# GRU step: the fp32 product of update gate and candidate moves to GpSimd, with the candidate tanh kept in SBUF

A Trainium2 kernel in raw Bass, reviewed for correctness before it was run.

## The reference

~~~python
import numpy as np
import jax
import jax.numpy as jnp
def _softmax(x, axis=-1):
    return jax.nn.softmax(x, axis=axis)
def _gelu(x):
    return jax.nn.gelu(x, approximate=True)
def _silu(x):
    return jax.nn.silu(x)
def _sigmoid(x):
    return jax.nn.sigmoid(x)
def _layernorm(x, axis=-1, eps=1e-05):
    m = jnp.mean(x, axis=axis, keepdims=True)
    v = jnp.var(x, axis=axis, keepdims=True)
    return (x - m) / jnp.sqrt(v + eps)
def _scatter_add(tgt, idx, src, axis=0):
    return tgt.at[idx].add(src)
def _segment_sum(src, seg, n):
    return jax.ops.segment_sum(src, seg, n)
kernel_name = 'mk_cond_resid_d2_seqx_r2_6880ef'
def setup_inputs(seed: int=0):
    np.random.seed(seed)
    _w = jnp.asarray
    def _rec_inputs():
        import jax
        import jax.numpy as jnp
        _rk = jax.random.key(seed)
        x = -0.000125 + 0.9999 * jax.random.normal(jax.random.fold_in(_rk, 1), (2, 2048, 512), jnp.float32)
        _lenS = 2048 - jax.random.randint(jax.random.fold_in(_rk, 7), (2,), 0, max(1, 2048 // 4) + 1, jnp.int32)
        _lenS2 = 2048 - jax.random.randint(jax.random.fold_in(_rk, 8), (2,), 0, max(1, 2048 // 4) + 1, jnp.int32)
        cond_1024 = 0.00782532 + 1.00527 * jax.random.normal(jax.random.fold_in(_rk, 11), (2, 512), jnp.float32)
        return (x, cond_1024)
    x, cond_1024 = _rec_inputs()
    def _L0_cond_setup():
        import jax, jax.numpy as jnp
        import numpy as np
        INV_SQRT2 = 0.7071067811865476
        key = jax.random.key(seed)
        k1, k2, k3, k4 = jax.random.split(key, 4)
        B, N, d = (8, 2048, 512)
        scale = 1.0 / np.sqrt(d)
        return {'v': jax.random.normal(k1, (B, N, d), dtype=jnp.float32), 'q_pool': jax.random.normal(k2, (B, d), dtype=jnp.float32), 'W1': jax.random.normal(k3, (d, d), dtype=jnp.float32) * scale, 'b1': jnp.zeros((d,), dtype=jnp.float32), 'W2': jax.random.normal(k4, (d, d), dtype=jnp.float32) * scale, 'b2': jnp.zeros((d,), dtype=jnp.float32)}
    _L0_cond_all = _L0_cond_setup()
    _L0_cond_in = {k: v for k, v in _L0_cond_all.items() if k in ('W1', 'b1', 'W2', 'b2')}
    del _L0_cond_all
    def _L1_cond_setup():
        import jax, jax.numpy as jnp
        import numpy as np
        B, T, D_IN, V_IN, E = (64, 128, 512, 512, 512)
        key = jax.random.key(seed)
        ks = jax.random.split(key, 16)
        s = 0.01
        return {'video': jax.random.normal(ks[0], (B, V_IN), jnp.float32), 'seq': jax.random.normal(ks[1], (B, T, D_IN), jnp.float32), 'W_z': jax.random.normal(ks[2], (D_IN, E), jnp.float32) * s, 'U_z': jax.random.normal(ks[3], (E, E), jnp.float32) * s, 'C_z': jax.random.normal(ks[4], (V_IN, E), jnp.float32) * s, 'b_z': jnp.zeros((E,), jnp.float32), 'W_r': jax.random.normal(ks[5], (D_IN, E), jnp.float32) * s, 'U_r': jax.random.normal(ks[6], (E, E), jnp.float32) * s, 'C_r': jax.random.normal(ks[7], (V_IN, E), jnp.float32) * s, 'b_r': jnp.zeros((E,), jnp.float32), 'W': jax.random.normal(ks[8], (D_IN, E), jnp.float32) * s, 'U': jax.random.normal(ks[9], (E, E), jnp.float32) * s, 'C': jax.random.normal(ks[10], (V_IN, E), jnp.float32) * s, 'b': jnp.zeros((E,), jnp.float32)}
    _L1_cond_all = _L1_cond_setup()
    _L1_cond_in = {k: v for k, v in _L1_cond_all.items() if k in ('W_z', 'U_z', 'C_z', 'b_z', 'W_r', 'U_r', 'C_r', 'b_r', 'W', 'U', 'C', 'b')}
    del _L1_cond_all
    return {'x': x, 'cond_1024': cond_1024, 'L0_cond_W1': _L0_cond_in['W1'], 'L0_cond_b1': _L0_cond_in['b1'], 'L0_cond_W2': _L0_cond_in['W2'], 'L0_cond_b2': _L0_cond_in['b2'], 'L1_cond_W_z': _L1_cond_in['W_z'], 'L1_cond_U_z': _L1_cond_in['U_z'], 'L1_cond_C_z': _L1_cond_in['C_z'], 'L1_cond_b_z': _L1_cond_in['b_z'], 'L1_cond_W_r': _L1_cond_in['W_r'], 'L1_cond_U_r': _L1_cond_in['U_r'], 'L1_cond_C_r': _L1_cond_in['C_r'], 'L1_cond_b_r': _L1_cond_in['b_r'], 'L1_cond_W': _L1_cond_in['W'], 'L1_cond_U': _L1_cond_in['U'], 'L1_cond_C': _L1_cond_in['C'], 'L1_cond_b': _L1_cond_in['b']}
def reference(x, cond_1024, L0_cond_W1, L0_cond_b1, L0_cond_W2, L0_cond_b2, L1_cond_W_z, L1_cond_U_z, L1_cond_C_z, L1_cond_b_z, L1_cond_W_r, L1_cond_U_r, L1_cond_C_r, L1_cond_b_r, L1_cond_W, L1_cond_U, L1_cond_C, L1_cond_b):
    import jax
    import jax.numpy as jnp
    def _L0_cond_ref(v, q_pool, W1, b1, W2, b2):
        import jax, jax.numpy as jnp
        import numpy as np
        INV_SQRT2 = 0.7071067811865476
        B, N, d = v.shape
        h = jax.nn.silu(q_pool @ W1.T + b1)
        gate = jax.nn.sigmoid(h @ W2.T + b2)[:, None, :]
        levels = int(np.log2(N))
        a = v
        details = []
        for _ in range(levels):
            e, o = (a[:, 0::2], a[:, 1::2])
            details.append((e - o) * INV_SQRT2)
            a = (e + o) * INV_SQRT2
        a = a * gate
        for dc in reversed(details):
            dc = dc * gate
            e = (a + dc) * INV_SQRT2
            o = (a - dc) * INV_SQRT2
            n = e.shape[1]
            a = jnp.stack([e, o], axis=2).reshape(B, 2 * n, d)
        return v + a
    def _L1_cond_ref(video, seq, W_z, U_z, C_z, b_z, W_r, U_r, C_r, b_r, W, U, C, b):
        import jax, jax.numpy as jnp
        import numpy as np
        B, T, D_IN, V_IN, E = (64, 128, 512, 512, 512)
        vz = video @ C_z + b_z
        vr = video @ C_r + b_r
        vh = video @ C + b
        xz = jnp.einsum('btd,de->bte', seq, W_z)
        xr = jnp.einsum('btd,de->bte', seq, W_r)
        xh = jnp.einsum('btd,de->bte', seq, W)
        def step(h, xs):
            xzt, xrt, xht = xs
            z = jax.nn.sigmoid(xzt + h @ U_z + vz)
            r = jax.nn.sigmoid(xrt + h @ U_r + vr)
            hh = jnp.tanh(xht + r * h @ U + vh)
            h_new = (1.0 - z) * h + z * hh
            return (h_new, h_new)
        h0 = jnp.zeros((seq.shape[0], U.shape[0]), seq.dtype)
        xs = (jnp.swapaxes(xz, 0, 1), jnp.swapaxes(xr, 0, 1), jnp.swapaxes(xh, 0, 1))
        _, out_t = jax.lax.scan(step, h0, xs)
        return jnp.swapaxes(out_t, 0, 1)
    x = x + _L0_cond_ref(x, cond_1024, L0_cond_W1, L0_cond_b1, L0_cond_W2, L0_cond_b2)
    x = x + _L1_cond_ref(cond_1024, x, L1_cond_W_z, L1_cond_U_z, L1_cond_C_z, L1_cond_b_z, L1_cond_W_r, L1_cond_U_r, L1_cond_C_r, L1_cond_b_r, L1_cond_W, L1_cond_U, L1_cond_C, L1_cond_b)
    return x
_drawn_inputs = setup_inputs
def setup_inputs(seed=0):
    import zlib
    import numpy as np
    out = dict(_drawn_inputs(seed))
    spreads = {'L0_cond_b1': (0.0, 0.8),
     'L0_cond_b2': (0.0, 0.8),
     'L1_cond_b_z': (0.0, 0.8),
     'L1_cond_b_r': (0.0, 2.0),
     'L1_cond_b': (0.0, 0.285)}
    factors = {'L1_cond_U_z': 8.0,
     'L1_cond_C_z': 5.675,
     'L1_cond_W_r': 8.0,
     'L1_cond_U_r': 44.177,
     'L1_cond_C_r': 8.0,
     'L1_cond_U': 5.69}
    for name, (base, spread) in spreads.items():
        noise = np.random.default_rng([zlib.crc32(name.encode()), seed]).standard_normal(out[name].shape)
        drawn = base * np.exp(spread * noise) if base else spread * noise
        out[name] = jnp.asarray(drawn.astype(out[name].dtype))
    for name, factor in factors.items():
        out[name] = (out[name] * factor).astype(out[name].dtype)
    return out
~~~

## The kernel before

This version passed the check below.

~~~python
from contextlib import ExitStack
import concourse.bass as bass
from concourse import mybir
ALU = mybir.AluOpType
ACT = mybir.ActivationFunctionType
F32 = mybir.dt.float32
F16 = mybir.dt.float16
I32 = mybir.dt.int32
AX_X = mybir.AxisListType.X
RMAX = bass.bass_isa.ReduceOp.max
P = 128
R, Z, H = 0, 1, 2
H_SCALE = 2.0 ** 13
EXP_MASK = 0x7F800000
def gru_kernel(nc, x, cond, W1, b1, W2, b2, W_z, U_z, C_z, b_z, W_r, U_r, C_r, b_r, W, U, C, b, out):
    B, T, D = x.shape
    K = D // P
    S = K * B
    HC = K // 2
    HS = S // 2
    TB = P // B
    NB = T // TB
    G = 3
    GM = G * K
    PARTS = 2
    ADDENDS = (2 * PARTS + 1, 2 * PARTS + 1, PARTS + 1)
    KEEP, NEW = 0, PARTS
    BODY = TB // GM
    TURN = TB - GM * BODY
    assert BODY > K and TURN >= 3
    with ExitStack() as ctx:
        def sb(name, shape, dt=F32):
            return ctx.enter_context(nc.sbuf_tensor(name, shape, dt))
        def psum(name):
            return ctx.enter_context(nc.psum_tensor(name, [P, 512], F32))
        ident = sb("ident", [P, P])
        w_in = sb("w_in", [P, GM, K, P])
        w_stage = sb("w_stage", [P, K, P])
        u_raw = sb("u_raw", [P, G, K, D])
        u_part = sb("u_part", [P, G, PARTS, K, D], F16)
        c_in = sb("c_in", [P, G, K, D])
        mlp_w = sb("mlp_w", [P, 2, K, D])
        mlp_wT = sb("mlp_wT", [P, 2, K, D])
        condT = sb("condT", [P, K, B])
        bias_in = sb("bias_in", [P, 5, K])
        mlp_pre = sb("mlp_pre", [P, 2, S])
        mlp_tanh = sb("mlp_tanh", [P, 2, S])
        mlp_sig = sb("mlp_sig", [P, 2, S])
        hidden = sb("hidden", [P, S])
        gate2 = sb("gate2", [P, S])
        v_raw = sb("v_raw", [P, G, S])
        v_bias = sb("v_bias", [P, GM, B])
        u_max = sb("u_max", [P, G])
        u_all = sb("u_all", [P, G])
        u_lim = sb("u_lim", [P, G])
        u_pow = sb("u_pow", [P, G])
        u_inv = sb("u_inv", [P, G])
        u_scale = sb("u_scale", [P, G])
        pre_scale = sb("pre_scale", [P, G])
        tanh_scale = sb("tanh_scale", [P, G])
        x_tok = sb("x_tok", [P, D])
        y_next = sb("y_next", [P, S, TB])
        y_cur = sb("y_cur", [P, S, TB])
        xp = sb("xp", [P, GM, 2 * TB, B])
        hist = sb("hist", [P, 2 * TB, S])
        oT = sb("oT", [P, S, TB])
        o_tok = sb("o_tok", [P, D])
        h_cur = sb("h_cur", [P, S])
        h_part = sb("h_part", [P, K, 2 * PARTS, B], F16)
        rh = sb("rh", [P, S])
        rh_part = sb("rh_part", [P, K, PARTS, B], F16)
        th_z = sb("th_z", [P, S])
        z_keep = sb("z_keep", [P, S])
        keep = sb("keep", [P, S])
        z_mul = sb("z_mul", [P, S])
        zn = sb("zn", [P, S])
        ps_z, ps_x, ps_o, ps_p = (psum(f"ps_{n}") for n in ("z", "x", "o", "p"))
        pair_r, pair_h = (ctx.enter_context(nc.psum_tensor(f"pair_{n}", [P, 2, 512], F32)) for n in "rh")
        ps_r, ps_h = ([pair[:, hf, :] for hf in range(2)] for pair in (pair_r, pair_h))
        SUM, TANH = 64, 96
        def cols(bank, g, m0, m1):
            a = ADDENDS[g]
            return bank[:, a * B * m0:a * B * m1].rearrange("p (m a b) -> p m a b", a=a, b=B)
        names = ("ld_misc ld_mlp ld_u ld_c ld_w ident_zero ident_ok "
                 "mlp_tr mlp_ev mlp1_mm mlp1_pre mlp1_th mlp1_sig mlp1_h mlp2_mm mlp2_pre mlp2_th mlp2_sig gate_ok "
                 "v_mm v_raw_ok v_ok umax_ok uall_ok upow scale_ok uhi u_ok w_ok "
                 "x_in x_tr y_ok y_copied proj0_mm proj0_ok wst_in proj_mm o_sum o_tr o_ev out_st "
                 "seed0 h0_ready r0_mm r1_mm z_mm z_keep h_ok h0_mm h1_mm r0_sum r1_sum z_sum h0_sum h1_sum r0_th r1_th z_th h0_th h1_th "
                 "rh32_0 rh32_1 rh0 rh1 keep_ok zn0 zn1 hs0 hs1 copied")
        s = {n: ctx.enter_context(nc.semaphore("s_" + n)) for n in names.split()}
        block = ctx.enter_context(nc.Block())
        chunked = lambda w: w.rearrange("(c p) n -> p c n", p=P)
        kb = lambda a: a.rearrange("p (k b) -> p k b", b=B)
        UG, WG, CG = (U_r, U_z, U), (W_r, W_z, W), (C_r, C_z, C)
        half = (slice(0, HS), slice(HS, S))
        BYTES = 16 * B
        @block.sync
        def _(sp):
            xb = [x[bb].rearrange("(n t) d -> n t d", t=TB) for bb in range(B)]
            ob = [out[bb].rearrange("(n t) d -> n t d", t=TB) for bb in range(B)]
            def load_x(n):
                for bb in range(B):
                    sp.dma_start(x_tok[bb * TB:(bb + 1) * TB, :], xb[bb][n]).then_inc(s["x_in"], 16)
            def store_out(n):
                for bb in range(B):
                    sp.dma_start(ob[bb][n], o_tok[bb * TB:(bb + 1) * TB, :]).then_inc(s["out_st"], 16)
            for n, w in enumerate((W1, W2)):
                sp.dma_start(mlp_w[:, n], chunked(w)).then_inc(s["ld_mlp"], 16)
            for k in range(K):
                sp.dma_start(condT[:, k, :], cond[:, k * P:(k + 1) * P].rearrange("b p -> p b"),
                             allow_slow_non_contiguous=True).then_inc(s["ld_misc"], 16)
            for n, v in enumerate((b1, b2, b_r, b_z, b)):
                sp.dma_start(bias_in[:, n, :], v.rearrange("(c p) -> p c", p=P),
                             allow_slow_non_contiguous=True).then_inc(s["ld_misc"], 16)
            load_x(0)
            for n, w in enumerate(UG):
                sp.dma_start(u_raw[:, n], chunked(w)).then_inc(s["ld_u"], 16)
            for n, w in enumerate(WG):
                for m in range(K):
                    sp.dma_start(w_in[:, n * K + m], chunked(w)[:, :, m * P:(m + 1) * P]).then_inc(s["ld_w"], 16)
            for n, w in enumerate(CG):
                sp.dma_start(c_in[:, n], chunked(w)).then_inc(s["ld_c"], 16)
            sp.wait_ge(s["x_tr"], 1)
            load_x(1)
            sp.wait_ge(s["w_ok"], G)
            with sp.Fori(0, NB) as n:
                sp.wait_ge(s["x_tr"], sp.snap(n + 2))
                load_x(sp.snap((n + 2) % NB))
                sp.wait_ge(s["o_ev"], sp.snap(n + 1))
                store_out(sp.snap((n + (NB - 1)) % NB))
                with sp.Fori(0, GM) as i:
                    sp.wait_ge(s["proj_mm"], sp.snap(n * GM + i + 1))
                    sp.dma_start(w_stage[:, :, :], w_in[:, i]).then_inc(s["wst_in"], 16)
            sp.wait_ge(s["o_ev"], NB + 1)
            store_out(NB - 1)
            sp.wait_ge(s["x_in"], BYTES * (NB + 2))
            sp.wait_ge(s["out_st"], BYTES * (NB + 2))
        @block.gpsimd
        def _(pool):
            nc.gpsimd.memset(ident[:, :], 0.0).then_inc(s["ident_zero"], 1)
            pool.wait_ge(s["ident_zero"], 1)
            nc.gpsimd.affine_select(out=ident[:, :], in_=ident[:, :], compare_op=ALU.not_equal, fill=1.0,
                                    base=0, pattern=[[-1, P]], channel_multiplier=1).then_inc(s["ident_ok"], 1)
            nc.gpsimd.memset(h_cur[:, :], 0.0)
            nc.gpsimd.memset(hist[:, TB:2 * TB, :], 0.0)
            nc.gpsimd.memset(y_cur[:, :, :], 0.0)
            nc.gpsimd.memset(h_part[:, 0:HC], 0.0).then_inc(s["hs0"], 1)
            nc.gpsimd.memset(h_part[:, HC:K], 0.0).then_inc(s["hs1"], 1)
            nc.gpsimd.memset(xp[:, :, TB:2 * TB, :], 0.0).then_inc(s["h0_ready"], 1)
            pool.wait_ge(s["umax_ok"], G)
            nc.gpsimd.partition_all_reduce(u_all[:, :], u_max[:, :], P, RMAX).then_inc(s["uall_ok"], 1)
        @block.tensor
        def _(pe):
            pe.wait_ge(s["ident_ok"], 1)
            def transpose_block(bank, src):
                for c in range(K):
                    last = nc.tensor.transpose(bank[:, c * P:(c + 1) * P], src(c), ident[:, :])
                return last
            pe.wait_ge(s["ld_mlp"], 16 * 2)
            for n in range(2):
                for ki in range(K):
                    i = n * K + ki
                    if i >= 2:
                        pe.wait_ge(s["mlp_ev"], i - 1)
                    transpose_block((ps_x, ps_p)[i % 2],
                                    lambda c: mlp_w[:, n, c, ki * P:(ki + 1) * P]).then_inc(s["mlp_tr"], 1)
            pe.wait_ge(s["ld_misc"], 16 * (5 + K))
            pe.wait_ge(s["mlp_ev"], 2 * K)
            def small_product(bank, col, weight, rhs):
                for m in range(K):
                    for k in range(K):
                        last = nc.tensor.matmul(bank[:, col + m * B:col + (m + 1) * B], weight[:, k, m * P:(m + 1) * P],
                                                rhs[:, k, :], start=(k == 0), stop=(k == K - 1))
                return last
            small_product(ps_o, 0, mlp_wT[:, 0], condT).then_inc(s["mlp1_mm"], 1)
            pe.wait_ge(s["mlp1_h"], 1)
            small_product(ps_o, 0, mlp_wT[:, 1], kb(hidden[:, :])).then_inc(s["mlp2_mm"], 1)
            pe.wait_ge(s["x_in"], BYTES)
            transpose_block(ps_x, lambda c: x_tok[:, c * P:(c + 1) * P]).then_inc(s["x_tr"], 1)
            def projection(bank, col, weight, k):
                return nc.tensor.matmul(bank[:, col:col + P], weight[:, k, :],
                                        y_next[:, k * B:(k + 1) * B, :].rearrange("p b t -> p (b t)"),
                                        start=(k == 0), stop=(k == K - 1))
            pe.wait_ge(s["w_ok"], G)
            pe.wait_ge(s["y_ok"], 1)
            pe.wait_ge(s["gate_ok"], 1)
            for g, bank in enumerate((ps_x, ps_o, ps_p)):
                for m in range(K):
                    for k in range(K):
                        last = projection(bank, m * P, w_in[:, g * K + m], k)
                last.then_inc(s["proj0_mm"], 1)
            pe.wait_ge(s["ld_c"], 16 * G)
            for g in range(G):
                last = small_product(ps_z, g * S, c_in[:, g], condT)
            last.then_inc(s["v_mm"], 1)
            pe.wait_ge(s["u_ok"], G)
            pe.wait_ge(s["seed0"], G)
            pe.wait_ge(s["h0_ready"], 1)
            def tile_product(bank, m, g, gm, k, parts, first):
                for part in range(PARTS):
                    last = nc.tensor.matmul(cols(bank, g, m, m + 1)[:, 0, 0:ADDENDS[g] - 1, :].rearrange("p a b -> p (a b)"),
                                            u_part[:, g, part, k, gm * P:(gm + 1) * P],
                                            parts[:, k, :, :].rearrange("p a b -> p (a b)"),
                                            start=first and part == 0, stop=False, skip_group_check=True)
                return last
            def steps(t0, count, proj=None, turn=None):
                for u in range(count):
                    t1 = pe.snap(t0 + (u + 1))
                    for kh in range(2):
                        pe.wait_ge(s[f"hs{kh}"], t1)
                        for mh in range(2):
                            for m in range(HC):
                                for k in range(kh * HC, (kh + 1) * HC):
                                    last = tile_product(ps_r[mh], m, R, mh * HC + m, k, h_part, k == 0 and m == 0)
                            if kh == 1:
                                last.then_inc(s[f"r{mh}_mm"], 1)
                    for m in range(K):
                        for k in range(K):
                            last = tile_product(ps_z, m, Z, m, k, h_part, k == 0 and m == 0)
                    last.then_inc(s["z_mm"], 1)
                    for mh in range(2):
                        for kh in range(2):
                            if mh == 0:
                                pe.wait_ge(s[f"rh{kh}"], t1)
                            for m in range(HC):
                                for k in range(kh * HC, (kh + 1) * HC):
                                    last = tile_product(ps_h[mh], m, H, mh * HC + m, k, rh_part, k == 0 and m == 0)
                        last.then_inc(s[f"h{mh}_mm"], 1)
                    if proj is not None:
                        if u == 0:
                            pe.wait_ge(s["wst_in"], proj[0])
                            pe.wait_ge(s["y_ok"], proj[1])
                        if u < K:
                            last = projection(ps_p, 0, w_stage, u)
                        if u == K - 1:
                            last.then_inc(s["proj_mm"], 1)
                    if turn is not None and u == 0:
                        pe.wait_ge(s["x_in"], turn[0])
                        transpose_block(ps_x, lambda c: x_tok[:, c * P:(c + 1) * P]).then_inc(s["x_tr"], 1)
                    if turn is not None and u == 1:
                        put_out(turn[1])
            def put_out(nb):
                pe.wait_ge(s["o_sum"], nb)
                transpose_block(ps_o, lambda c: oT[:, c * B:(c + 1) * B, :].rearrange("p b t -> p (b t)"))\
                    .then_inc(s["o_tr"], 1)
            with pe.Fori(0, NB) as n:
                nb = pe.snap(n + 1)
                steps(pe.snap(n * TB), TURN, turn=(pe.snap(n * BYTES + 2 * BYTES), nb))
                y_count = pe.snap(n + 2)
                with pe.Fori(0, GM) as i:
                    steps(pe.snap(n * TB + i * BODY + TURN), BODY, proj=(pe.snap((n * GM + i + 1) * 16), y_count))
            put_out(NB + 1)
        @block.scalar
        def _(act):
            A = nc.scalar.activation
            act.sem_inc(s["out_st"], BYTES)
            for n, nm in enumerate(("mlp1", "mlp2")):
                act.wait_ge(s[nm + "_pre"], 1)
                A(mlp_tanh[:, n, :], mlp_pre[:, n, :], ACT.Tanh, scale=0.5).then_inc(s[nm + "_th"], 1)
            act.wait_ge(s["scale_ok"], 1)
            for g in range(G):
                A(u_part[:, g, 0], u_raw[:, g], ACT.Copy, scale=u_scale[:, g:g + 1]).then_inc(s["uhi"], 1)
            def seed(banks, g, at):
                src = xp[:, g * K:(g + 1) * K, at, :]
                if g == Z:
                    return A(cols(banks, Z, 0, K)[:, :, ADDENDS[Z] - 1, :], src, ACT.Copy)
                a = ADDENDS[g]
                to = banks[:, :, 0:a * HS].rearrange("p h (m a b) -> p h m a b", a=a, b=B)
                return A(to[:, :, :, a - 1, :], src.rearrange("p (h m) b -> p h m b", h=2), ACT.Copy)
            act.wait_ge(s["h0_ready"], 1)
            act.wait_ge(s["proj0_ok"], 2 * G)
            for g, banks in ((R, pair_r), (Z, ps_z), (H, pair_h)):
                seed(banks, g, 0).then_inc(s["seed0"], 1)
            scale_reg = [act.alloc_register(f"tanh_scale_{g}") for g in range(G)]
            for g in range(G):
                act.reg_load(scale_reg[g], tanh_scale[0:1, g:g + 1].bitcast(I32))
            def tanh(to, bank, g, n, wait, t1, done):
                act.wait_ge(s[wait], t1)
                A(to, bank[:, SUM:SUM + n], ACT.Tanh, scale=scale_reg[g]).then_inc(s[done], 1)
            def steps(t0, count, ring, turn=None):
                for u in range(count):
                    t1 = act.snap(t0 + (u + 1))
                    prv = act.snap(ring + (u - 1) if u else (ring + (2 * TB - 1)) % (2 * TB))
                    nxt = act.snap(ring + (u + 1) if u < count - 1 else (ring + count) % (2 * TB))
                    for hf in range(2):
                        tanh(ps_r[hf][:, TANH:TANH + HS], ps_r[hf], R, HS, f"r{hf}_sum", t1, f"r{hf}_th")
                    A(hist[:, prv, :], h_cur[:, :], ACT.Copy)
                    tanh(th_z[:, :], ps_z, Z, S, "z_sum", t1, "z_th")
                    seed(pair_r, R, nxt)
                    act.wait_ge(s["z_th"], t1)
                    A(z_keep[:, :], th_z[:, :], ACT.Copy, scale=-0.5, bias=0.5).then_inc(s["z_keep"], 1)
                    A(z_mul[:, :], th_z[:, :], ACT.Copy, scale=H_SCALE / 2, bias=H_SCALE / 2)
                    tanh(ps_h[0][:, TANH:TANH + HS], ps_h[0], H, HS, "h0_sum", t1, "h0_th")
                    seed(ps_z, Z, nxt)
                    tanh(ps_h[1][:, TANH:TANH + HS], ps_h[1], H, HS, "h1_sum", t1, "h1_th")
                    act.wait_ge(s["zn1"], t1)
                    seed(pair_h, H, nxt)
                    if turn is not None and u == 1:
                        act.wait_ge(s["o_sum"], turn)
                        A(y_cur[:, :, :], y_next[:, :, :], ACT.Copy).then_inc(s["y_copied"], 1)
                    if turn is not None and u == 2:
                        put_out(turn)
            def put_out(nb):
                act.wait_ge(s["o_tr"], nb)
                act.wait_ge(s["out_st"], nb * BYTES if isinstance(nb, int) else act.snap(nb * BYTES))
                A(o_tok[:, :], ps_o[:, :], ACT.Copy).then_inc(s["o_ev"], 1)
            with act.Fori(0, NB) as n:
                steps(act.snap(n * TB), TURN, act.snap((n % 2) * TB), act.snap(n + 1))
                with act.Fori(0, GM) as i:
                    steps(act.snap(n * TB + i * BODY + TURN), BODY, act.snap((n % 2) * TB + i * BODY + TURN))
            act.wait_ge(s["h_ok"], T)
            A(hist[:, (T - 1) % (2 * TB), :], h_cur[:, :], ACT.Copy).then_inc(s["copied"], 1)
            put_out(NB + 1)
        @block.vector
        def _(dve):
            V = nc.vector
            for i in range(2 * K):
                dve.wait_ge(s["mlp_tr"], i + 1)
                V.tensor_copy(mlp_wT[:, i // K, i % K, :], (ps_x, ps_p)[i % 2][:, :]).then_inc(s["mlp_ev"], 1)
            dve.wait_ge(s["ld_misc"], 16 * (5 + K))
            def bcast(v):
                return v.unsqueeze(2).broadcast_to([P, K, B])
            def mlp_layer(n):
                nm = ("mlp1", "mlp2")[n]
                dve.wait_ge(s[nm + "_mm"], 1)
                V.tensor_tensor(kb(mlp_pre[:, n, :]), kb(ps_o[:, 0:S]), bcast(bias_in[:, n, :]),
                                ALU.add).then_inc(s[nm + "_pre"], 1)
                dve.wait_ge(s[nm + "_th"], 1)
                V.tensor_scalar(mlp_sig[:, n, :], mlp_tanh[:, n, :], 0.5, 0.5, ALU.mult, ALU.add).then_inc(s[nm + "_sig"], 1)
                dve.wait_ge(s[nm + "_sig"], 1)
                if n == 0:
                    dve.wait_ge(s["mlp1_pre"], 1)
                    V.tensor_tensor(hidden[:, :], mlp_pre[:, 0, :], mlp_sig[:, 0, :], ALU.mult).then_inc(s["mlp1_h"], 1)
                else:
                    V.tensor_scalar(gate2[:, :], mlp_sig[:, 1, :], 2.0, None, ALU.add).then_inc(s["gate_ok"], 1)
            dve.wait_ge(s["ld_u"], 16 * G)
            for g in range(G):
                V.tensor_reduce(u_max[:, g:g + 1], u_raw[:, g].rearrange("p k n -> p (k n)"), AX_X, ALU.max,
                                apply_absolute_value=True).then_inc(s["umax_ok"], 1)
            mlp_layer(0)
            dve.wait_ge(s["uall_ok"], 1)
            V.tensor_scalar(u_lim[:, :], u_all[:, :], 1e-20, 1e20, ALU.max, ALU.min).then_inc(s["upow"], 1)
            dve.wait_ge(s["upow"], 1)
            V.tensor_scalar(u_pow[:, :].bitcast(I32), u_lim[:, :].bitcast(I32), EXP_MASK, None,
                            ALU.bitwise_and).then_inc(s["upow"], 1)
            dve.wait_ge(s["upow"], 2)
            V.tensor_scalar(u_inv[:, :].bitcast(I32), u_pow[:, :].bitcast(I32), EXP_MASK, None,
                            ALU.bitwise_xor).then_inc(s["upow"], 1)
            for g in range(G):
                V.tensor_scalar(tanh_scale[:, g:g + 1], u_pow[:, g:g + 1], 2.0 ** -28, None, ALU.mult)
            dve.wait_ge(s["upow"], 3)
            for g in range(G):
                V.tensor_scalar(pre_scale[:, g:g + 1], u_inv[:, g:g + 1], 2.0 ** (27 if g == H else 26), None, ALU.mult)
            V.tensor_scalar(u_scale[:, :], u_inv[:, :], 2.0 ** 13, None, ALU.mult).then_inc(s["scale_ok"], 1)
            dve.wait_ge(s["ld_w"], 16 * GM)
            dve.wait_ge(s["scale_ok"], 1)
            for g in range(G):
                wg = w_in[:, g * K:(g + 1) * K].rearrange("p m k n -> p (m k n)")
                V.tensor_scalar(wg, wg, pre_scale[:, g:g + 1], None, ALU.mult).then_inc(s["w_ok"], 1)
            mlp_layer(1)
            dve.wait_ge(s["gate_ok"], 1)
            def make_y(nb):
                dve.wait_ge(s["x_tr"], nb)
                V.tensor_tensor(y_next[:, :, :], ps_x[:, :].rearrange("p (c t) -> p c t", t=TB),
                                gate2[:, :].unsqueeze(2).broadcast_to([P, S, TB]), ALU.mult).then_inc(s["y_ok"], 1)
            make_y(1)
            for g in range(G):
                dve.wait_ge(s["uhi"], g + 1)
                flat = lambda a: a.rearrange("p k n -> p (k n)")
                V.scalar_tensor_tensor(flat(u_part[:, g, 1]), flat(u_raw[:, g]), u_scale[:, g:g + 1],
                                       flat(u_part[:, g, 0]), ALU.mult, ALU.subtract).then_inc(s["u_ok"], 1)
            dve.wait_ge(s["v_mm"], 1)
            for g in range(G):
                last = V.tensor_tensor(kb(v_raw[:, g, :]), kb(ps_z[:, g * S:(g + 1) * S]), bcast(bias_in[:, 2 + g, :]), ALU.add)
            last.then_inc(s["v_raw_ok"], 1)
            dve.wait_ge(s["v_raw_ok"], 1)
            for g in range(G):
                last = V.tensor_scalar(v_bias[:, g * K:(g + 1) * K, :], kb(v_raw[:, g, :]), pre_scale[:, g:g + 1], None, ALU.mult)
            last.then_inc(s["v_ok"], 1)
            dve.wait_ge(s["v_ok"], 1)
            for g, bank in enumerate((ps_x, ps_o, ps_p)):
                dve.wait_ge(s["proj0_mm"], g + 1)
                src = bank[:, :].rearrange("p (m b t) -> p m t b", b=B, t=TB)
                for bb in range(B):
                    V.tensor_tensor(xp[:, g * K:(g + 1) * K, 0:TB, bb], src[:, :, :, bb],
                                    v_bias[:, g * K:(g + 1) * K, bb:bb + 1].broadcast_to([P, K, TB]),
                                    ALU.add).then_inc(s["proj0_ok"], 1)
            dve.wait_ge(s["h0_ready"], 1)
            dve.sem_inc(s["proj_mm"], 1)
            def total(bank, g, m, done):
                return V.tensor_reduce(bank[:, SUM:SUM + m * B].rearrange("p (m b) -> p m b", b=B),
                                       cols(bank, g, 0, m).rearrange("p m a b -> p m b a"), AX_X, ALU.add).then_inc(s[done], 1)
            def step(t1):
                kc = (slice(0, HC), slice(HC, K))
                def gated_high(hf):
                    dve.wait_ge(s[f"r{hf}_th"], t1)
                    V.scalar_tensor_tensor(rh_part[:, kc[hf], 0, :], kb(ps_r[hf][:, TANH:TANH + HS]), 1.0,
                                           kb(h_cur[:, half[hf]]), ALU.add, ALU.mult)
                def gated_full(hf):
                    V.scalar_tensor_tensor(rh[:, half[hf]], ps_r[hf][:, TANH:TANH + HS], 1.0, h_cur[:, half[hf]],
                                           ALU.add, ALU.mult).then_inc(s[f"rh32_{hf}"], 1)
                def gated_low(hf):
                    dve.wait_ge(s[f"rh32_{hf}"], t1)
                    V.tensor_tensor(rh_part[:, kc[hf], 1, :], kb(rh[:, half[hf]]), rh_part[:, kc[hf], 0, :],
                                    ALU.subtract).then_inc(s[f"rh{hf}"], 1)
                for hf in range(2):
                    dve.wait_ge(s[f"r{hf}_mm"], t1)
                    total(ps_r[hf], R, HC, f"r{hf}_sum")
                gated_high(0)
                gated_full(0)
                gated_high(1)
                gated_low(0)
                gated_full(1)
                gated_low(1)
                dve.wait_ge(s["z_mm"], t1)
                total(ps_z, Z, K, "z_sum")
                dve.wait_ge(s["h0_mm"], t1)
                total(ps_h[0], H, HC, "h0_sum")
                dve.wait_ge(s["z_keep"], t1)
                V.tensor_tensor(h_part[:, :, KEEP, :], kb(z_keep[:, :]), kb(h_cur[:, :]), ALU.mult)
                V.tensor_tensor(keep[:, :], z_keep[:, :], h_cur[:, :], ALU.mult).then_inc(s["keep_ok"], 1)
                def keep_low():
                    dve.wait_ge(s["keep_ok"], t1)
                    V.tensor_tensor(h_part[:, :, KEEP + 1, :], kb(keep[:, :]), h_part[:, :, KEEP, :], ALU.subtract)
                def new_high(hf):
                    dve.wait_ge(s[f"h{hf}_th"], t1)
                    V.tensor_tensor(h_part[:, kc[hf], NEW, :], kb(z_mul[:, half[hf]]),
                                    kb(ps_h[hf][:, TANH:TANH + HS]), ALU.mult)
                def new_full(hf):
                    V.tensor_tensor(zn[:, half[hf]], z_mul[:, half[hf]], ps_h[hf][:, TANH:TANH + HS],
                                    ALU.mult).then_inc(s[f"zn{hf}"], 1)
                def new_low(hf):
                    dve.wait_ge(s[f"zn{hf}"], t1)
                    V.tensor_tensor(h_part[:, kc[hf], NEW + 1, :], kb(zn[:, half[hf]]), h_part[:, kc[hf], NEW, :],
                                    ALU.subtract).then_inc(s[f"hs{hf}"], 1)
                new_high(0)
                dve.wait_ge(s["h1_mm"], t1)
                total(ps_h[1], H, HC, "h1_sum")
                new_full(0)
                keep_low()
                new_low(0)
                new_high(1)
                new_full(1)
                new_low(1)
                V.tensor_tensor(h_cur[:, :], keep[:, :], zn[:, :], ALU.add).then_inc(s["h_ok"], 1)
            def store_projection(count, i, ring):
                dve.wait_ge(s["proj_mm"], count)
                V.tensor_tensor(xp[:, i, bass.ds(ring, TB), :].rearrange("p t b -> p b t"),
                                ps_p[:, 0:P].rearrange("p (b t) -> p b t", t=TB),
                                v_bias[:, i, :].unsqueeze(2).broadcast_to([P, B, TB]), ALU.add)
            def make_out(ring):
                V.scalar_tensor_tensor(oT[:, :, :], hist[:, bass.ds(ring, TB), :].rearrange("p t c -> p c t"), 1.0 / H_SCALE,
                                       y_cur[:, :, :], ALU.mult, ALU.add).then_inc(s["o_sum"], 1)
            def steps(t0, count, proj=None, turn=None):
                for u in range(count):
                    step(dve.snap(t0 + (u + 1)))
                    if proj is not None and u == K - 1:
                        store_projection(*proj)
                    if turn is not None and u == 0:
                        make_out(turn[0])
                    if turn is not None and u == 2:
                        dve.wait_ge(s["y_copied"], turn[1])
                        make_y(turn[2])
            with dve.Fori(0, NB) as n:
                other = dve.snap(((n + 1) % 2) * TB)
                steps(dve.snap(n * TB), TURN, turn=(other, dve.snap(n + 1), dve.snap(n + 2)))
                with dve.Fori(0, GM) as i:
                    steps(dve.snap(n * TB + i * BODY + TURN), BODY, proj=(dve.snap(n * GM + i + 2), i, other))
            dve.wait_ge(s["copied"], 1)
            make_out((NB - 1) % 2 * TB)
_INS = ["x", "cond_1024", "L0_cond_W1", "L0_cond_b1", "L0_cond_W2", "L0_cond_b2",
        "L1_cond_W_z", "L1_cond_U_z", "L1_cond_C_z", "L1_cond_b_z",
        "L1_cond_W_r", "L1_cond_U_r", "L1_cond_C_r", "L1_cond_b_r",
        "L1_cond_W", "L1_cond_U", "L1_cond_C", "L1_cond_b"]
def kernel(**inputs):
    import numpy as _np
    import concourse.bacc as _bacc
    from concourse import mybir as _mybir
    from concourse.bass_utils import run_bass_kernel_spmd as _run
    nc = _bacc.Bacc("TRN2", target_bir_lowering=False, num_devices=1)
    arrays, args = {}, []
    for name in _INS:
        a = _np.ascontiguousarray(inputs[name])
        arrays[f"in_{name}"] = a
        args.append(nc.dram_tensor(f"in_{name}", a.shape, _mybir.dt.from_np(a.dtype), kind="ExternalInput").ap())
    shape = inputs["x"].shape
    args.append(nc.dram_tensor("out_dram", shape, _mybir.dt.float32, kind="ExternalOutput").ap())
    gru_kernel(nc, *args)
    r = _run(nc, [arrays], core_ids=[0])
    return r.results[0]["out_dram"]
~~~

## The change

The recurrent step is bound by a long chain of small VectorE instructions. The change takes the full-precision product `zn = z_mul * tanh` off VectorE and gives it to the idle GpSimd, which runs its own loop over all T steps. GpSimd cannot read PSUM, so ScalarE now writes the candidate tanh to an SBUF tile `th_h`. ScalarE then no longer has to wait for the product before it reseeds the candidate's PSUM banks. New semaphores `zh0` and `zh1` order the fp16 high part, still made on VectorE, before the low part that subtracts it.

~~~diff
--- before.py
+++ after.py
@@ -73,8 +73,9 @@
         z_keep = sb("z_keep", [P, S])
         keep = sb("keep", [P, S])
         z_mul = sb("z_mul", [P, S])
         zn = sb("zn", [P, S])
+        th_h = sb("th_h", [P, S])
         ps_z, ps_x, ps_o, ps_p = (psum(f"ps_{n}") for n in ("z", "x", "o", "p"))
         pair_r, pair_h = (ctx.enter_context(nc.psum_tensor(f"pair_{n}", [P, 2, 512], F32)) for n in "rh")
         ps_r, ps_h = ([pair[:, hf, :] for hf in range(2)] for pair in (pair_r, pair_h))
         SUM, TANH = 64, 96
@@ -85,9 +86,9 @@
                  "mlp_tr mlp_ev mlp1_mm mlp1_pre mlp1_th mlp1_sig mlp1_h mlp2_mm mlp2_pre mlp2_th mlp2_sig gate_ok "
                  "v_mm v_raw_ok v_ok umax_ok uall_ok upow scale_ok uhi u_ok w_ok "
                  "x_in x_tr y_ok y_copied proj0_mm proj0_ok wst_in proj_mm o_sum o_tr o_ev out_st "
                  "seed0 h0_ready r0_mm r1_mm z_mm z_keep h_ok h0_mm h1_mm r0_sum r1_sum z_sum h0_sum h1_sum r0_th r1_th z_th h0_th h1_th "
-                 "rh32_0 rh32_1 rh0 rh1 keep_ok zn0 zn1 hs0 hs1 copied")
+                 "rh32_0 rh32_1 zh0 zh1 rh0 rh1 keep_ok zn0 zn1 hs0 hs1 copied")
         s = {n: ctx.enter_context(nc.semaphore("s_" + n)) for n in names.split()}
         block = ctx.enter_context(nc.Block())
         chunked = lambda w: w.rearrange("(c p) n -> p c n", p=P)
         kb = lambda a: a.rearrange("p (k b) -> p k b", b=B)
@@ -148,8 +149,17 @@
             nc.gpsimd.memset(h_part[:, HC:K], 0.0).then_inc(s["hs1"], 1)
             nc.gpsimd.memset(xp[:, :, TB:2 * TB, :], 0.0).then_inc(s["h0_ready"], 1)
             pool.wait_ge(s["umax_ok"], G)
             nc.gpsimd.partition_all_reduce(u_all[:, :], u_max[:, :], P, RMAX).then_inc(s["uall_ok"], 1)
+            def steps(t0, count):
+                for u in range(count):
+                    t1 = pool.snap(t0 + (u + 1))
+                    for hf in range(2):
+                        pool.wait_ge(s[f"h{hf}_th"], t1)
+                        nc.gpsimd.tensor_tensor(zn[:, half[hf]], z_mul[:, half[hf]], th_h[:, half[hf]],
+                                                ALU.mult).then_inc(s[f"zn{hf}"], 1)
+            with pool.Fori(0, T // 8) as n:
+                steps(pool.snap(n * 8), 8)
         @block.tensor
         def _(pe):
             pe.wait_ge(s["ident_ok"], 1)
             def transpose_block(bank, src):
@@ -289,12 +299,11 @@
                     seed(pair_r, R, nxt)
                     act.wait_ge(s["z_th"], t1)
                     A(z_keep[:, :], th_z[:, :], ACT.Copy, scale=-0.5, bias=0.5).then_inc(s["z_keep"], 1)
                     A(z_mul[:, :], th_z[:, :], ACT.Copy, scale=H_SCALE / 2, bias=H_SCALE / 2)
-                    tanh(ps_h[0][:, TANH:TANH + HS], ps_h[0], H, HS, "h0_sum", t1, "h0_th")
+                    tanh(th_h[:, half[0]], ps_h[0], H, HS, "h0_sum", t1, "h0_th")
                     seed(ps_z, Z, nxt)
-                    tanh(ps_h[1][:, TANH:TANH + HS], ps_h[1], H, HS, "h1_sum", t1, "h1_th")
-                    act.wait_ge(s["zn1"], t1)
+                    tanh(th_h[:, half[1]], ps_h[1], H, HS, "h1_sum", t1, "h1_th")
                     seed(pair_h, H, nxt)
                     if turn is not None and u == 1:
                         act.wait_ge(s["o_sum"], turn)
                         A(y_cur[:, :, :], y_next[:, :, :], ACT.Copy).then_inc(s["y_copied"], 1)
@@ -424,24 +433,20 @@
                     V.tensor_tensor(h_part[:, :, KEEP + 1, :], kb(keep[:, :]), h_part[:, :, KEEP, :], ALU.subtract)
                 def new_high(hf):
                     dve.wait_ge(s[f"h{hf}_th"], t1)
                     V.tensor_tensor(h_part[:, kc[hf], NEW, :], kb(z_mul[:, half[hf]]),
-                                    kb(ps_h[hf][:, TANH:TANH + HS]), ALU.mult)
-                def new_full(hf):
-                    V.tensor_tensor(zn[:, half[hf]], z_mul[:, half[hf]], ps_h[hf][:, TANH:TANH + HS],
-                                    ALU.mult).then_inc(s[f"zn{hf}"], 1)
+                                    kb(th_h[:, half[hf]]), ALU.mult).then_inc(s[f"zh{hf}"], 1)
                 def new_low(hf):
+                    dve.wait_ge(s[f"zh{hf}"], t1)
                     dve.wait_ge(s[f"zn{hf}"], t1)
                     V.tensor_tensor(h_part[:, kc[hf], NEW + 1, :], kb(zn[:, half[hf]]), h_part[:, kc[hf], NEW, :],
                                     ALU.subtract).then_inc(s[f"hs{hf}"], 1)
                 new_high(0)
                 dve.wait_ge(s["h1_mm"], t1)
                 total(ps_h[1], H, HC, "h1_sum")
-                new_full(0)
                 keep_low()
                 new_low(0)
                 new_high(1)
-                new_full(1)
                 new_low(1)
                 V.tensor_tensor(h_cur[:, :], keep[:, :], zn[:, :], ALU.add).then_inc(s["h_ok"], 1)
             def store_projection(count, i, ring):
                 dve.wait_ge(s["proj_mm"], count)
~~~

## The check

The check is the build for the chip, then a run in the instruction-level simulator with its race detector on. The run must end, and the outputs must be finite and agree with the reference within bounds. The ways it can end:

A. it passes
B. a data race: two accesses to the same memory (SBUF, PSUM or DRAM) that nothing orders, a PSUM bank conflict among them
C. a semaphore race: a wait that different increments can meet, or an increment or clear that is not ordered with a wait and can change what the wait sees
D. deadlock or hang: instructions wait on each other for ever, whether the build finds the cycle, the simulator stops, or the run times out
E. NaN or inf turns up in an output or on the way
F. wrong values: finite, but they differ from the reference by more than the check allows
G. a read of memory that was never written or still holds another tile's data, or an access out of bounds
H. the build refuses the kernel: no space, an operand or instruction that the hardware rules do not allow, or a check of the builder such as low-precision accumulation
I. the chip stops the program with an error

## The review, before the run

Sizes: B=2, K=4, S=8, HS=4, TB=64, NB=32, GM=12, BODY=5, TURN=4, T=2048.

**Counts.**
- The new Pool loop is `pool.Fori(0, T // 8)` with 8 steps inside, so 256 × 8 = 2048 steps. Its threshold `n * 8 + u + 1` runs 1..2048.
- The other engines run 32 × (4 + 12 × 5) = 2048 steps with the same numbering.
- `h0_th` and `h1_th` rise once per step on ScalarE. `zn0` and `zn1` rise once per step, now only on Pool. `zh0` and `zh1` rise once per step on VectorE.

**`th_h`.**
- ScalarE writes each half, then increments `h{hf}_th`. Pool and `new_high` both wait for it.
- Overwrite: the tanh of step t+1 waits for `h{hf}_sum` at t+1. VectorE issues that total after `new_low` of step t, which waited for `zn{hf}` (Pool's read done) and `zh{hf}` (its own read done). Closed for both halves.

**`zn`.**
- Pool writes it. `new_low(hf)` waits for `zn{hf}`, and the final `h_cur` add follows both waits.
- Overwrite: Pool at t+1 needs `h0_th` at t+1, hence `h0_sum` at t+1, which follows the `h_cur` add of step t in VectorE order. The old version already relied on VectorE's in-order completion: ScalarE's `hist` copy of `h_cur` waits only for `r0_sum` and `r1_sum`.

**`z_mul`.**
- It has no increment of its own, but ScalarE issues it before the `h0` tanh, so `h0_th` covers it, as it did for VectorE before.
- It is rewritten at t+1 after `z_sum` at t+1, which comes after VectorE's waits for `zn0` and `zn1` at t. Pool's reads are therefore done.

**Removed `act.wait_ge(s["zn1"], t1)`.** This is the place that deserves the least trust.
- It kept `seed(pair_h, H, nxt)` away from VectorE reads of the tanh columns in the same banks. The skill page on PSUM says that two engines on one bank and quadrant collide even at disjoint columns.
- Those reads are gone: `new_high` uses `th_h`, and `new_full` is deleted. VectorE's remaining uses of the banks are the two `total` calls.
- ScalarE has waited for `h0_sum` and `h1_sum` before the seed, and each total waited for its `h{mh}_mm`. Both PE and VectorE are therefore out.
- PE returns to these banks only after `rh0` at t+1. That depends on `r0_th` at t+1, issued after the seed on ScalarE.
- No other buffer loses its order: ScalarE's next instruction in the step loop waits for `r0_sum` at t+1, a later point of VectorE than the old wait. The `turn` work at u=1 has its own `o_sum` wait.

**`h_part`.** Previously the `zn` wait also covered the high part, because `new_full` followed `new_high` on VectorE. Pool's increment would not cover it, and `wait_ge(s[f"zh{hf}"], t1)` replaces that cover. `hs{hf}` still comes from `new_low`, after `keep_low`.

**Other seeds.** `seed(pair_r)` precedes `h0_th`, hence `hs0`. `seed(ps_z)` precedes `h1_th`, hence `hs1`. Both reach PE in time.

**Deadlock.** VectorE issues `total(ps_h[1])` before it waits for `zn0`, so ScalarE can reach the `h1` tanh. Pool needs only the two tanh increments. No cycle.

**Pool legality.** Operands are SBUF fp32 [128, 4] with no PSUM. The skill page on GpSimd warns that consecutive Pool instructions do not order its cores. The two products of a step write disjoint halves on native partitions, and each has its own increment. VectorE and Pool may block each other on the shared port, which costs time only.

**Space and initialisation.** `th_h` adds 32 bytes per partition, and there are about 72 semaphores out of the 256 on the core, of which some are reserved. `th_h` and `zn` are written before any read.

**Numerics.** The product is the same fp32 product, and the high and low split is unchanged.

**What remains.** Some doubt covers a Pool loop after `partition_all_reduce` and the build's view of it.

A 0.90, B 0.04, C 0.01, D 0.015, E 0.005, F 0.01, G 0.005, H 0.01, I 0.005

Forecast: A

## The result

The version passed the check. It also gave the right result on a Trainium2 chip.

## An earlier try

An earlier version of this change was refused by the build:

~~~text
ValueError: I-178: Engine Pool is invalid for TensorScalarPtr instruction. Must be DVE. A scalar_tensor_tensor runs only on the Vector engine (DVE), and the compiler refuses the program. Use nc.vector.scalar_tensor_tensor
  line 494, in kernel: gru_kernel(nc, *args)
  line 140, in gru_kernel: @block.gpsimd
  line 167, in _: steps(pool.snap(n * TURN), TURN)
  line 160, in steps: nc.gpsimd.scalar_tensor_tensor(rh[:, half[hf]], th_r[:, half[hf]], 1.0, h_cur[:, half[hf]],
~~~

From that version to this one:

~~~diff
--- before.py
+++ after.py
@@ -74,12 +74,11 @@
         keep = sb("keep", [P, S])
         z_mul = sb("z_mul", [P, S])
         zn = sb("zn", [P, S])
-        th_r = sb("th_r", [P, S])
         th_h = sb("th_h", [P, S])
         ps_z, ps_x, ps_o, ps_p = (psum(f"ps_{n}") for n in ("z", "x", "o", "p"))
         pair_r, pair_h = (ctx.enter_context(nc.psum_tensor(f"pair_{n}", [P, 2, 512], F32)) for n in "rh")
         ps_r, ps_h = ([pair[:, hf, :] for hf in range(2)] for pair in (pair_r, pair_h))
-        SUM = 64
+        SUM, TANH = 64, 96
         def cols(bank, g, m0, m1):
             a = ADDENDS[g]
             return bank[:, a * B * m0:a * B * m1].rearrange("p (m a b) -> p m a b", a=a, b=B)
@@ -88,7 +87,7 @@
                  "v_mm v_raw_ok v_ok umax_ok uall_ok upow scale_ok uhi u_ok w_ok "
                  "x_in x_tr y_ok y_copied proj0_mm proj0_ok wst_in proj_mm o_sum o_tr o_ev out_st "
                  "seed0 h0_ready r0_mm r1_mm z_mm z_keep h_ok h0_mm h1_mm r0_sum r1_sum z_sum h0_sum h1_sum r0_th r1_th z_th h0_th h1_th "
-                 "rh32_0 rh32_1 rh0 rh1 keep_ok zn0 zn1 hs0 hs1 copied")
+                 "rh32_0 rh32_1 zh0 zh1 rh0 rh1 keep_ok zn0 zn1 hs0 hs1 copied")
         s = {n: ctx.enter_context(nc.semaphore("s_" + n)) for n in names.split()}
         block = ctx.enter_context(nc.Block())
         chunked = lambda w: w.rearrange("(c p) n -> p c n", p=P)
@@ -154,17 +153,12 @@
             def steps(t0, count):
                 for u in range(count):
                     t1 = pool.snap(t0 + (u + 1))
-                    pool.wait_ge(s["h_ok"], t1)
-                    for hf in range(2):
-                        pool.wait_ge(s[f"r{hf}_th"], t1)
-                        nc.gpsimd.scalar_tensor_tensor(rh[:, half[hf]], th_r[:, half[hf]], 1.0, h_cur[:, half[hf]],
-                                                       ALU.add, ALU.mult).then_inc(s[f"rh32_{hf}"], 1)
                     for hf in range(2):
                         pool.wait_ge(s[f"h{hf}_th"], t1)
                         nc.gpsimd.tensor_tensor(zn[:, half[hf]], z_mul[:, half[hf]], th_h[:, half[hf]],
                                                 ALU.mult).then_inc(s[f"zn{hf}"], 1)
-            with pool.Fori(0, T // TURN) as n:
-                steps(pool.snap(n * TURN), TURN)
+            with pool.Fori(0, T // 8) as n:
+                steps(pool.snap(n * 8), 8)
         @block.tensor
         def _(pe):
             pe.wait_ge(s["ident_ok"], 1)
@@ -299,7 +293,7 @@
                     prv = act.snap(ring + (u - 1) if u else (ring + (2 * TB - 1)) % (2 * TB))
                     nxt = act.snap(ring + (u + 1) if u < count - 1 else (ring + count) % (2 * TB))
                     for hf in range(2):
-                        tanh(th_r[:, half[hf]], ps_r[hf], R, HS, f"r{hf}_sum", t1, f"r{hf}_th")
+                        tanh(ps_r[hf][:, TANH:TANH + HS], ps_r[hf], R, HS, f"r{hf}_sum", t1, f"r{hf}_th")
                     A(hist[:, prv, :], h_cur[:, :], ACT.Copy)
                     tanh(th_z[:, :], ps_z, Z, S, "z_sum", t1, "z_th")
                     seed(pair_r, R, nxt)
@@ -323,7 +317,7 @@
                 steps(act.snap(n * TB), TURN, act.snap((n % 2) * TB), act.snap(n + 1))
                 with act.Fori(0, GM) as i:
                     steps(act.snap(n * TB + i * BODY + TURN), BODY, act.snap((n % 2) * TB + i * BODY + TURN))
-            act.wait_ge(s["h_ok"], T + 1)
+            act.wait_ge(s["h_ok"], T)
             A(hist[:, (T - 1) % (2 * TB), :], h_cur[:, :], ACT.Copy).then_inc(s["copied"], 1)
             put_out(NB + 1)
         @block.vector
@@ -402,7 +396,6 @@
                                     ALU.add).then_inc(s["proj0_ok"], 1)
             dve.wait_ge(s["h0_ready"], 1)
             dve.sem_inc(s["proj_mm"], 1)
-            dve.sem_inc(s["h_ok"], 1)
             def total(bank, g, m, done):
                 return V.tensor_reduce(bank[:, SUM:SUM + m * B].rearrange("p (m b) -> p m b", b=B),
                                        cols(bank, g, 0, m).rearrange("p m a b -> p m b a"), AX_X, ALU.add).then_inc(s[done], 1)
@@ -410,8 +403,11 @@
                 kc = (slice(0, HC), slice(HC, K))
                 def gated_high(hf):
                     dve.wait_ge(s[f"r{hf}_th"], t1)
-                    V.scalar_tensor_tensor(rh_part[:, kc[hf], 0, :], kb(th_r[:, half[hf]]), 1.0,
+                    V.scalar_tensor_tensor(rh_part[:, kc[hf], 0, :], kb(ps_r[hf][:, TANH:TANH + HS]), 1.0,
                                            kb(h_cur[:, half[hf]]), ALU.add, ALU.mult)
+                def gated_full(hf):
+                    V.scalar_tensor_tensor(rh[:, half[hf]], ps_r[hf][:, TANH:TANH + HS], 1.0, h_cur[:, half[hf]],
+                                           ALU.add, ALU.mult).then_inc(s[f"rh32_{hf}"], 1)
                 def gated_low(hf):
                     dve.wait_ge(s[f"rh32_{hf}"], t1)
                     V.tensor_tensor(rh_part[:, kc[hf], 1, :], kb(rh[:, half[hf]]), rh_part[:, kc[hf], 0, :],
@@ -420,8 +416,10 @@
                     dve.wait_ge(s[f"r{hf}_mm"], t1)
                     total(ps_r[hf], R, HC, f"r{hf}_sum")
                 gated_high(0)
+                gated_full(0)
                 gated_high(1)
                 gated_low(0)
+                gated_full(1)
                 gated_low(1)
                 dve.wait_ge(s["z_mm"], t1)
                 total(ps_z, Z, K, "z_sum")
@@ -436,8 +434,9 @@
                 def new_high(hf):
                     dve.wait_ge(s[f"h{hf}_th"], t1)
                     V.tensor_tensor(h_part[:, kc[hf], NEW, :], kb(z_mul[:, half[hf]]),
-                                    kb(th_h[:, half[hf]]), ALU.mult)
+                                    kb(th_h[:, half[hf]]), ALU.mult).then_inc(s[f"zh{hf}"], 1)
                 def new_low(hf):
+                    dve.wait_ge(s[f"zh{hf}"], t1)
                     dve.wait_ge(s[f"zn{hf}"], t1)
                     V.tensor_tensor(h_part[:, kc[hf], NEW + 1, :], kb(zn[:, half[hf]]), h_part[:, kc[hf], NEW, :],
                                     ALU.subtract).then_inc(s[f"hs{hf}"], 1)
~~~

## Which parts matter

Each of these was run through the same check:

- the change without its part at lines 152 to 152 (from `@block.tensor`) of the kernel before: deadlocked ("DeadlockException: Deadlock detected! / simulate(): machine quiescent with 44 timeline(s) still parked — deadlock: /   core 0 I-1409: parked on SemWait { wait: SyncWait { sync_type: semaphore, id: 150, ant_name: Some("s_r0_sum"), wait_mode: sem_ge_reg, wait_value: None, wait_reg: Some("Activation_tmp_1406") }, receive_overhead_ns: 8 }")
- the change without its part at lines 293 to 296 (from `tanh(ps_h[0][:, TANH:TANH + HS], ps_h[0], H, HS, "h0_sum", t1, "h0_th"`) of the kernel before: read memory that it had not written, or went out of bounds ("RuntimeError: Attempt to read data for sbuf tensor th_h (id: 47) accessed memory that's uninitialized")
- the change without its part at lines 428 to 433 (from `kb(ps_h[hf][:, TANH:TANH + HS]), ALU.mult)`) of the kernel before: read memory that it had not written, or went out of bounds ("RuntimeError: Attempt to read data for psum tensor pair_h (id: 6) accessed memory that's uninitialized")

## Why

The version passed with the race detector on. The runs with a part left out show what the new hand-over needs, and code order explains the rest.

**Pool loop and `zn`.** `with pool.Fori(0, T // 8) as n:` runs 256 trips of 8 steps, 2048 in all, against thresholds 1 to 2048. The other engines run 32 × (4 + 12 × 5) = 2048 steps. Pool is now the only producer of `zn0` and `zn1`.

Without the loop the simulator reported a deadlock, with a ScalarE wait on `s_r0_sum` among the parked timelines. In the first step VectorE issues `total(ps_h[1], H, HC, "h1_sum")`, then stops in `new_low(0)` at `dve.wait_ge(s[f"zn{hf}"], t1)`. ScalarE finishes that step and comes to the second step's `r0_sum`. VectorE's total for that step lies behind its own stop, so ScalarE waits for VectorE, and VectorE for an increment nobody makes.

**`th_h`.** Writer and readers had to move together. With ScalarE still writing the PSUM columns, the run stopped on an uninitialised read of `th_h`. With `new_high` still reading PSUM, it stopped on one of `pair_h`.

Reuse is ordered too. ScalarE's next tanh waits for `h{hf}_sum`. VectorE issues that total after the `new_low` that waited for `zn{hf}` (Pool has read) and `zh{hf}` (VectorE has read). The same waits protect `z_mul`, which ScalarE rewrites only after the next step's `z_sum`. Pool's next write of `zn` waits for the next step's `h{hf}_th`, hence for an `h{hf}_sum` total that VectorE issues after the `h_cur` add, its last read of `zn`.

**The dropped `act.wait_ge(s["zn1"], t1)`.** It held `seed(pair_h, H, nxt)` back from VectorE's reads of the tanh columns in the same banks. Both reads have left PSUM. What remains there is the two totals, and ScalarE has passed `h0_sum` and `h1_sum` before the seed. PE comes back only after `rh0` of the next step, which needs an `r0_th` that ScalarE issues after the seed. Dropping the wait while `new_high` or `new_full` still read those columns would have left a bank conflict (not run).

**`zh0` and `zh1`.** Before, `new_full` followed `new_high` on VectorE, so its `zn` increment covered both. Pool's increment says nothing of VectorE's write. Half 1 is tightest: `new_high(1)` and `new_low(1)` are adjacent. Without `dve.wait_ge(s[f"zh{hf}"], t1)` no semaphore would order the write of the high part before the low part reads it. That is not run: the third run drops more than the `zh` pair and stops on `pair_h`.

**Legality.** The earlier try also put `nc.gpsimd.scalar_tensor_tensor` on Pool and was refused: "Engine Pool is invalid for TensorScalarPtr instruction. Must be DVE." This version's Pool loop issues only an SBUF `tensor_tensor`, and the gated product stays on VectorE. The earlier try had no `zh` semaphores, but the build stopped first, so it does not show whether their absence would have been caught.

**Not settled.** No run puts the `zn1` wait back alone, none removes the `zh` waits alone, and nothing shown gives a time.

## On a chip

This version also gave the right result on a Trainium2 chip. The check counts a PSUM bank conflict among its races, and it reported none with the `zn1` wait gone. On the chip the Trainium skill's page "PSUM — Partial Sum Buffer" says that two engines on one bank and quadrant at once raise an error or get wrong data even at disjoint columns. Here the tanh reads have left those banks, and the waits on `h0_sum` and `h1_sum` keep ScalarE's seed off VectorE's totals.

## The review in hindsight

The forecast of A was right. The step that decided it was asking of the removed `zn1` wait what it had protected, and finding "Those reads are gone: `new_high` uses `th_h`, and `new_full` is deleted", then naming the `h0_sum` and `h1_sum` waits that still stand before the seed.

The second deciding step was on `h_part`: it saw that a `zn` increment from Pool no longer covers VectorE's high part and that `zh` takes over. The deadlock paragraph also read the order correctly: `total(ps_h[1])` stands before the wait on `zn0`, and the run without the Pool loop parks where that order predicts.

The remaining doubt was vague. The phrase "a Pool loop after `partition_all_reduce`" names no concrete hazard. Whether Pool accepts the chosen instruction was a sharper question, since the earlier try was refused for a different instruction on Pool. The review checked operand space and dtype for `tensor_tensor`, but did not say why this builder call is allowed on Pool.

## What to carry to other kernels

When an instruction moves to another engine, list everything its old semaphore increment covered by program order; where a reader relied on the old one alone, writes that stayed behind need a wait on an increment of their own or of a later compute instruction of their engine, or an explicit drain. When a wait is removed, name each access it kept apart and point to the line that moved that access, and to what orders it in its new place, or to the wait that still orders it. Change the writer and every reader of a relocated buffer together, and check that the new engine accepts the instruction: the build here refused `scalar_tensor_tensor` on Pool and took `tensor_tensor`.
